# Ordering of the last batch's late value tiles against the score matmuls that share their PSUM banks

A Trainium2 kernel in raw Bass, reviewed for correctness before it was run.

## The reference

~~~python
import numpy as np
import jax
import jax.numpy as jnp
def _softmax(x, axis=-1):
    return jax.nn.softmax(x, axis=axis)
def _gelu(x):
    return jax.nn.gelu(x, approximate=True)
def _silu(x):
    return jax.nn.silu(x)
def _sigmoid(x):
    return jax.nn.sigmoid(x)
def _layernorm(x, axis=-1, eps=1e-05):
    m = jnp.mean(x, axis=axis, keepdims=True)
    v = jnp.var(x, axis=axis, keepdims=True)
    return (x - m) / jnp.sqrt(v + eps)
def _scatter_add(tgt, idx, src, axis=0):
    return tgt.at[idx].add(src)
def _segment_sum(src, seg, n):
    return jax.ops.segment_sum(src, seg, n)
kernel_name = 'mk_decoder_preln_d1_seqx_r2_9893c3'
def setup_inputs(seed: int=0):
    np.random.seed(seed)
    _w = jnp.asarray
    def _rec_inputs():
        import jax
        import jax.numpy as jnp
        _rk = jax.random.key(seed)
        x = 7.22e-05 + 1 * jax.random.normal(jax.random.fold_in(_rk, 1), (8, 512, 512), jnp.float32)
        _lenS = 512 - jax.random.randint(jax.random.fold_in(_rk, 7), (8,), 0, max(1, 512 // 4) + 1, jnp.int32)
        _lenS2 = 512 - jax.random.randint(jax.random.fold_in(_rk, 8), (8,), 0, max(1, 512 // 4) + 1, jnp.int32)
        _ctx_1024P = jax.random.normal(jax.random.fold_in(_rk, 11), (8, 16, 512), jnp.float32)
        _ctx_1024c = jax.random.dirichlet(jax.random.fold_in(_rk, 511), 0.3 * jnp.ones((16,), jnp.float32), (8, 512))
        _ctx_1024t = jnp.einsum('bsk,bkd->bsd', _ctx_1024c, _ctx_1024P)
        _ctx_1024t = _ctx_1024t * jax.lax.rsqrt(jnp.mean(jnp.square(_ctx_1024t)) + 1e-12) * 0.953939
        ctx_1024 = 4.13588e-05 + 0.999923 * (_ctx_1024t + 0.3 * jax.random.normal(jax.random.fold_in(_rk, 611), (8, 512, 512), jnp.float32))
        return (x, ctx_1024)
    x, ctx_1024 = _rec_inputs()
    def _L0_attn_setup():
        import jax, jax.numpy as jnp
        import numpy as np
        key = jax.random.key(seed)
        k1, k2, k3 = jax.random.split(key, 3)
        bs, seqlen, hidden = (2, 1024, 512)
        s, h = (4, 128)
        std = 0.02
        num_layers = 12
        hidden_states = jax.random.normal(k1, (bs, seqlen, hidden), dtype=jnp.float32)
        q_scale = 1.0 / np.sqrt(2.0 * num_layers * h)
        queries = jax.random.normal(k2, (s, h, h * s), dtype=jnp.float32) * std * q_scale
        combiners = jax.random.normal(k3, (s, h * s, h), dtype=jnp.float32) * (std * q_scale)
        return {'hidden_states': hidden_states, 'queries': queries, 'combiners': combiners}
    _L0_attn_all = _L0_attn_setup()
    _L0_attn_in = {k: v for k, v in _L0_attn_all.items() if k in ('queries', 'combiners')}
    del _L0_attn_all
    def _L0_xattn_setup():
        import jax, jax.numpy as jnp
        import numpy as np
        B, S, E, A = (4, 1024, 512, 512)
        key = jax.random.key(seed)
        ks = jax.random.split(key, 6)
        scale = 1.0 / np.sqrt(E)
        return {'query': jax.random.normal(ks[0], (B, S, E), jnp.float32), 'key': jax.random.normal(ks[1], (B, S, E), jnp.float32), 'value': jax.random.normal(ks[2], (B, S, E), jnp.float32), 'Wq': jax.random.normal(ks[3], (E, A), jnp.float32) * scale, 'bq': jnp.zeros((A,), jnp.float32), 'Wk': jax.random.normal(ks[4], (E, A), jnp.float32) * scale, 'bk': jnp.zeros((A,), jnp.float32), 'Wv': jax.random.normal(ks[5], (E, A), jnp.float32) * scale, 'bv': jnp.zeros((A,), jnp.float32)}
    _L0_xattn_all = _L0_xattn_setup()
    _L0_xattn_in = {k: v for k, v in _L0_xattn_all.items() if k in ('Wq', 'bq', 'Wk', 'bk', 'Wv', 'bv')}
    del _L0_xattn_all
    def _L0_ffn_setup():
        import jax, jax.numpy as jnp
        import numpy as np
        B, S, D = (1, 1024, 512)
        F = 704
        E = 16
        K = 2
        CAP_FACTOR = 1.25
        def _mlp(h, wg, wu, wd):
            return jax.nn.silu(h @ wg) * (h @ wu) @ wd
        key = jax.random.key(seed)
        ks = jax.random.split(key, 10)
        sd = 0.02
        return {'x': jax.random.normal(ks[0], (B, S, D), jnp.float32), 'router_w': jax.random.normal(ks[1], (D, E), jnp.float32) * sd, 'router_b': jnp.zeros((E,), jnp.float32), 'w_gate': jax.random.normal(ks[2], (E, D, F), jnp.float32) * sd, 'w_up': jax.random.normal(ks[3], (E, D, F), jnp.float32) * sd, 'w_down': jax.random.normal(ks[4], (E, F, D), jnp.float32) * sd, 'sw_gate': jax.random.normal(ks[5], (D, F), jnp.float32) * sd, 'sw_up': jax.random.normal(ks[6], (D, F), jnp.float32) * sd, 'sw_down': jax.random.normal(ks[7], (F, D), jnp.float32) * sd}
    _L0_ffn_all = _L0_ffn_setup()
    _L0_ffn_in = {k: v for k, v in _L0_ffn_all.items() if k in ('router_w', 'router_b', 'w_gate', 'w_up', 'w_down', 'sw_gate', 'sw_up', 'sw_down')}
    del _L0_ffn_all
    return {'x': x, 'ctx_1024': ctx_1024, 'L0_attn_queries': _L0_attn_in['queries'], 'L0_attn_combiners': _L0_attn_in['combiners'], 'L0_xattn_Wq': _L0_xattn_in['Wq'], 'L0_xattn_bq': _L0_xattn_in['bq'], 'L0_xattn_Wk': _L0_xattn_in['Wk'], 'L0_xattn_bk': _L0_xattn_in['bk'], 'L0_xattn_Wv': _L0_xattn_in['Wv'], 'L0_xattn_bv': _L0_xattn_in['bv'], 'L0_ffn_router_w': _L0_ffn_in['router_w'], 'L0_ffn_router_b': _L0_ffn_in['router_b'], 'L0_ffn_w_gate': _L0_ffn_in['w_gate'], 'L0_ffn_w_up': _L0_ffn_in['w_up'], 'L0_ffn_w_down': _L0_ffn_in['w_down'], 'L0_ffn_sw_gate': _L0_ffn_in['sw_gate'], 'L0_ffn_sw_up': _L0_ffn_in['sw_up'], 'L0_ffn_sw_down': _L0_ffn_in['sw_down']}
def reference(x, ctx_1024, L0_attn_queries, L0_attn_combiners, L0_xattn_Wq, L0_xattn_bq, L0_xattn_Wk, L0_xattn_bk, L0_xattn_Wv, L0_xattn_bv, L0_ffn_router_w, L0_ffn_router_b, L0_ffn_w_gate, L0_ffn_w_up, L0_ffn_w_down, L0_ffn_sw_gate, L0_ffn_sw_up, L0_ffn_sw_down):
    import jax
    import jax.numpy as jnp
    def _L0_attn_ref(hidden_states, queries, combiners):
        import jax, jax.numpy as jnp
        import numpy as np
        s, h, _ = queries.shape
        bs, S, E = hidden_states.shape
        x = hidden_states.reshape(bs, S, s, h)
        qw = queries.reshape(s, h, s, h)
        Q = jnp.einsum('btae,aeqf->qbtaf', x, qw)
        pre = jnp.einsum('qbtaf,buqf->qbtau', Q, x)
        attn = jnp.einsum('qbtau,buqg->abtqg', pre, x)
        attn = attn.reshape(s, bs, S, s * h)
        out = jnp.einsum('abtk,akg->btag', attn, combiners)
        return out.reshape(bs, S, s * h)
    def _L0_xattn_ref(query, key, value, Wq, bq, Wk, bk, Wv, bv):
        import jax, jax.numpy as jnp
        import numpy as np
        B, S, E, A = (4, 1024, 512, 512)
        q = jnp.einsum('bse,ea->bsa', query, Wq) + bq
        k = jnp.einsum('bse,ea->bsa', key, Wk) + bk
        v = jnp.einsum('bse,ea->bsa', value, Wv) + bv
        inv_sqrt_d = 1.0 / jnp.sqrt(jnp.asarray(A, q.dtype))
        scores = jnp.einsum('bqa,bka->bqk', q, k) * inv_sqrt_d
        probs = jax.nn.softmax(scores, axis=-1)
        return jnp.einsum('bqk,bka->bqa', probs, v)
    def _L0_ffn_ref(x, router_w, router_b, w_gate, w_up, w_down, sw_gate, sw_up, sw_down):
        import jax, jax.numpy as jnp
        import numpy as np
        B, S, D = (1, 1024, 512)
        F = 704
        E = 16
        K = 2
        CAP_FACTOR = 1.25
        def _mlp(h, wg, wu, wd):
            return jax.nn.silu(h @ wg) * (h @ wu) @ wd
        b, s, d = x.shape
        N = b * s
        NK = N * K
        C = int(np.ceil(CAP_FACTOR * NK / E))
        x_tokens = x.reshape(N, d)
        logits = x_tokens @ router_w + router_b
        probs = jax.nn.softmax(logits, axis=-1)
        vals, idx = jax.lax.top_k(probs, K)
        vals = vals / (jnp.sum(vals, axis=-1, keepdims=True) + 1e-09)
        idx_flat = idx.reshape(NK)
        vals_flat = vals.reshape(NK)
        oh_e = jax.nn.one_hot(idx_flat, E, dtype=x.dtype)
        pos = (jnp.cumsum(oh_e, axis=0) * oh_e).sum(axis=1) - 1
        within = (pos < C).astype(x.dtype)
        pos_c = jnp.clip(pos, 0, C - 1).astype(jnp.int32)
        token_ids = jnp.arange(NK) // K
        x_pair = x_tokens[token_ids] * within[:, None]
        expert_inputs = jnp.zeros((E, C, d), x.dtype).at[idx_flat, pos_c].add(x_pair)
        expert_outputs = jax.vmap(_mlp)(expert_inputs, w_gate, w_up, w_down)
        gathered = expert_outputs[idx_flat, pos_c] * (vals_flat * within)[:, None]
        output_tokens = gathered.reshape(N, K, d).sum(axis=1)
        return x + _mlp(x, sw_gate, sw_up, sw_down) + output_tokens.reshape(b, s, d)
    x = x + _L0_attn_ref(_layernorm(x, axis=-1), L0_attn_queries, L0_attn_combiners)
    x = x + _L0_xattn_ref(_layernorm(x, axis=-1), ctx_1024, ctx_1024, L0_xattn_Wq, L0_xattn_bq, L0_xattn_Wk, L0_xattn_bk, L0_xattn_Wv, L0_xattn_bv)
    x = x + _L0_ffn_ref(_layernorm(x, axis=-1), L0_ffn_router_w, L0_ffn_router_b, L0_ffn_w_gate, L0_ffn_w_up, L0_ffn_w_down, L0_ffn_sw_gate, L0_ffn_sw_up, L0_ffn_sw_down)
    return x
_drawn_inputs = setup_inputs
def setup_inputs(seed=0):
    import zlib
    import numpy as np
    out = dict(_drawn_inputs(seed))
    spreads = {'L0_xattn_bq': (0.0, 0.41),
     'L0_xattn_bk': (0.0, 0.8),
     'L0_xattn_bv': (0.0, 0.1),
     'L0_ffn_router_b': (0.0, 0.774)}
    factors = {'L0_attn_queries': 3.213,
     'L0_attn_combiners': 3.169,
     'L0_ffn_router_w': 3.258,
     'L0_ffn_w_gate': 3.095,
     'L0_ffn_w_up': 3.024,
     'L0_ffn_w_down': 3.032}
    for name, (base, spread) in spreads.items():
        noise = np.random.default_rng([zlib.crc32(name.encode()), seed]).standard_normal(out[name].shape)
        drawn = base * np.exp(spread * noise) if base else spread * noise
        out[name] = jnp.asarray(drawn.astype(out[name].dtype))
    for name, factor in factors.items():
        out[name] = (out[name] * factor).astype(out[name].dtype)
    return out
~~~

## The kernel before

This version failed with a data race:

~~~text
PsumBankConflict: PSUM bank conflict (core 0): PE WRITE(ps5) and the earlier Activation READ(ps5) both use PSUM bank 5, partitions 0-31, and nothing orders them: the earlier instruction is Activation instruction #369 and engine PE is only synchronized with Activation instructions through #364. Two engines may not access one 2048-byte PSUM bank within the same 32-partition quadrant at the same time, reads included and whether or not their bytes overlap (here partitions 0-127 on Activation and 0-127 on PE): the bank is one single-ported RAM per partition and the hardware does not arbitrate. On trn2 the NEFF runs to completion and NRT reports TRAINIUM_NC_ERROR_TYPE_PSUM_COLLISION (NRT_EXEC_COMPLETED_WITH_ERR, code 1004), a colliding read can return corrupted data and a colliding Activation or DVE write is mostly dropped; measured for every pairing of a PE write, an Activation read or write and a DVE read or write in one block, clean across quadrants and across banks. Order the two with a semaphore wait, or put them on different banks. (neuron-cc's scheduler fences such pairs, in a pass concourse does not run; Tile serializes the accesses to each PSUM bank.)
Prior Instruction I-3651 : ACT Activation wait:S[s_mm_V]>=30 out=[dt.float32r@buffer27_75_set+512:[[2048, 128], [1, 512]]] in=[dt.float32@ps5_set:[[512, 128], [1, 512]], 0, 1, 0] func=ActivationFunctionType.Copy  update:S[s_vh]++1
[cut]
~~~

Parts that the change does not touch are left out, as marked.

~~~python
from contextlib import ExitStack
import concourse.bass as bass
from concourse import mybir
F32 = mybir.dt.float32
F32R = mybir.dt.float32r
BF16 = mybir.dt.bfloat16
I32 = mybir.dt.int32
U32 = mybir.dt.uint32
U16 = mybir.dt.uint16
ALU = mybir.AluOpType
ACT = mybir.ActivationFunctionType
AX_X = mybir.AxisListType.X
P = 128
B, S, D = 8, 512, 512
NT = S // P
NC = D // P
H = NC
N = B * S
E, K, F = 16, 2, 704
CAP = -(-5 * N * K // (4 * E))
ET = CAP // P
NSLOT = E * ET
FC = -(-F // P)
FH = F - (FC - 1) * P
GU = 2 * (FC - 1) + 1
WC = GU + FC
PAD = CAP
EPS = 1e-5
SCALE = float(D) ** -0.5
BANKS = 8
ROWS = 98
XS = 3
# ... lines 33 to 40 left out
def build(nc, a):
    Y = nc.dram_tensor("tokens_normed", (N + PAD, 2 * D), U16, kind="Internal").ap()
    slots = nc.dram_tensor("slots", (E * CAP, 2), F32, kind="Internal").ap()
    with ExitStack() as ctx:
        def sb(name, shape, dt):
            return ctx.enter_context(nc.sbuf_tensor(name, shape, dt))
# ... lines 47 to 51 left out
        shared = {
# ... lines 53 to 55 left out
            "ps": [ctx.enter_context(nc.psum_tensor(f"ps{i}", [P, 512], F32)) for i in range(BANKS)],
# ... lines 57 to 59 left out
def phase1(nc, ctx, a, Y, shared, at):
# ... lines 61 to 63 left out
    def sb(name, shape, dt):
        return ctx.enter_context(nc.sbuf_tensor(name, shape, dt))
    def sem(name):
        return ctx.enter_context(nc.semaphore(name))
    BANK = {"Y1T": (0, 1, 2, 3), "V": (4, 5, 6, 7), "Q": (4, 5, 6, 7), "G": (1,), "YT": (2, 3, 4, 5),
            "T": (6, 7, 0, 1), "SC": (2, 3, 4, 5), "M": (7,), "PT": (0, 1, 2, 3), "A": (5, 6, 7, 0), "PV": (1, 2, 3, 4),
            "W": (5, 6, 7, 0), "KR": (4,), "QB": (2,), "LP": (6,), "LX": (7,), "X": (7,)}
    LATE = {"V1": 1, "V2": 2, "V3": 3}
# ... lines 72 to 77 left out
    s_mm = {k: ctx.enter_context(nc.semaphore(f"s_mm_{k}")) for k in BANK}
    s_ev = {k: ctx.enter_context(nc.semaphore(f"s_ev_{k}")) for k in BANK}
# ... lines 80 to 84 left out
    WH, WL = at(22, [NC, D], F32R), at(26, [NC, D], F32R)
    VWH, VWL = at(30, [NC, D], F32R), at(34, [NC, D], F32R)
    QT = at(0, [H, H, P])
    CT = at(4, [H, H * P])
# ... lines 89 to 105 left out
    G = at(12, [H * P])
    M = at(13, [H * P])
# ... lines 108 to 518 left out
                if b >= 1:
                    key_row_bias()
            if name in LATE:
                residual(LATE[name])
            if name == "Y1T":
                for c in range(NC):
                    dve.wait_ge(s_y1h, NC * b + c + 1)
                    filled(dve, "Y1T", b, c)
                    bank = bank_of("Y1T", b, c)
                    dve.tensor_tensor(y1l[:, c, :], bank[:], y1h[:, c, :].bitcast(F32), ALU.subtract)\
                        .then_inc(s_ev["Y1T"], 1)
            if name == "Q":
                for c in range(NC):
                    dve.wait_ge(s_qh, NC * b + c + 1)
                    filled(dve, "Q", b, c)
                    bank = bank_of("Q", b, c)
                    dve.scalar_tensor_tensor(ql[:, c, :], bank[:], qbias[:, 2 * c:2 * c + 1],
                                               qh[:, c, :].bitcast(F32), ALU.add, ALU.subtract)\
                        .then_inc(s_ev["Q"], 1)
            if name == "SC":
                dve.wait_ge(s_krow, b + 1)
                for t in range(NT):
                    filled(dve, "SC", b, t)
                    bank = bank_of("SC", b, t)
                    link(dve.reduce_max(smax[:, t:t + 1], bank[:], AX_X))
                    link(dve.tensor_tensor(mr[:, t:t + 1], smax[:, t:t + 1], krow[:, t:t + 1], ALU.add))
                    dve.tensor_scalar(nbias[:, t:t + 1], mr[:, t:t + 1], krow[:, t:t + 1], -SCALE,
                                      ALU.subtract, ALU.mult).then_inc(s_nb, 1)
            if name == "PT":
                for c in range(NT):
                    dve.wait_ge(s_ph, NT * b + c + 1)
                    filled(dve, "PT", b, c)
                    bank = bank_of("PT", b, c)
                    dve.tensor_tensor(pl[:, c, :], bank[:], ph[:, c, :].bitcast(F32), ALU.subtract)\
                        .then_inc(s_ev["PT"], 1)
            if name == "PV":
                drained(dve, "SC", b, NT - 1)
                link(dve.reciprocal(rinv[:], rsum[:]))
                for t in range(NT):
                    filled(dve, "PV", b, t)
                    dve.wait_ge(s_xb, NT * b + t + 1)
                    bank = bank_of("PV", b, t)
                    dve.scalar_tensor_tensor(x[b % XS][:, t, :], bank[:], rinv[:, t:t + 1],
                                                   x[b % XS][:, t, :], ALU.mult, ALU.add).then_inc(s_ev["PV"], 1)
            if name == "LN2":
                drained(dve, "PV", b, NT - 1)
                deviations(2, b, s_y2)
            if name == "L1":
                filled(dve, "LX", b)
                bank = bank_of("LX", b)[:, 0:NT * 2 * E].rearrange("p (t m) -> p t m", m=2 * E)
                link(dve.tensor_tensor(lg[:], bank[:, :, 0:E], rb_all[:].unsqueeze(1).to_broadcast([P, NT, E]), ALU.add))
                dve.tensor_tensor(lg[:], bank[:, :, E:2 * E], lg[:], ALU.add).then_inc(s_ev["LX"], 1)
                drained(dve, "LX", b)
                dve.tensor_reduce(lmax[:], lg[:], AX_X, ALU.max, negate=True).then_inc(s_lg, 1)
            if name == "L2":
                dve.wait_ge(s_le, NT * (b + 1))
                link(dve.reciprocal(linv[:], lsum[:]))
                link(dve.tensor_tensor(lg[:], lg[:], linv[:].unsqueeze(2).to_broadcast([P, NT, E]), ALU.mult))
                for t in range(NT):
                    last = dve.max(top[:, t, :], lg[:, t, :])
                link(last)
                for t in range(NT):
                    last = dve.max_index(topi[:, t, :], top[:, t, :], lg[:, t, :])
                link(last)
                link(dve.tensor_copy(eidx[:], topi[:, :, 0:K]))
                for k in range(K):
                    last = dve.tensor_tensor(oh[:, k], iota_e[:].unsqueeze(1).to_broadcast([P, NT, E]),
                                             eidx[:, :, k:k + 1].to_broadcast([P, NT, E]), ALU.is_equal)
                link(last)
                dve.tensor_tensor(picked[:], oh[:, 0], oh[:, 1], ALU.add).then_inc(s_pick, 1)
                link(dve.tensor_tensor(linv[:], top[:, :, 0], top[:, :, 1], ALU.add))
                link(dve.tensor_scalar(linv[:], linv[:], 1e-9, None, ALU.add))
                link(dve.reciprocal(linv[:], linv[:]))
                for k in range(K):
                    last = dve.tensor_tensor(pairs[:, b, k, :, 1], top[:, :, k], linv[:], ALU.mult)
                last.then_inc(s_pair, 1)
            if name == "X":
                filled(dve, "X", b)
                bank = bank_of("X", b, 0)
                for k in range(K):
                    last = dve.tensor_tensor(pos2[:, k], bank[:, 0:NT * E].rearrange("p (t e) -> p t e", e=E),
                                             oh[:, k], ALU.mult)
                last.then_inc(s_ev["X"], 1)
                drained(dve, "X", b)
                link(dve.tensor_reduce(pos[:], pos2[:], AX_X, ALU.add))
                link(dve.tensor_scalar(slot[:], pos[:], float(CAP), float(1 << 16), ALU.is_ge, ALU.mult))
                link(dve.tensor_tensor(slot[:], slot[:], pos[:], ALU.add))
                for k in range(K):
                    last = dve.scalar_tensor_tensor(slot[:, k], eidx[:, :, k], float(CAP), slot[:, k],
                                                    ALU.mult, ALU.add)
                link(last)
                dve.tensor_copy(slot_u[:, b], slot[:]).then_inc(s_pair, 1)
                for t in range(NT):
                    last = dve.tensor_tensor(count[:], count[:], picked[:, t, :], ALU.add)
                    if t < NT - 1:
                        link(last)
                last.then_inc(s_cnt, 1)
                dve.wait_ge(s_cnt, b + 1)
        return step
    def tensor(pe):
        def f32_group(out, pairs):
            for i, (left, right) in enumerate(pairs):
                last = pe.matmul(out, left, right, start=(i == 0), stop=(i == len(pairs) - 1))
            return last
        def transposes(step, b, src, c):
            for t in range(NT):
                last = pe.transpose(bank_of(step, b, c)[:, t * P:(t + 1) * P], src[:, t, c * P:(c + 1) * P],
                                    ident[:])
            last.then_inc(s_mm[step], 1)
        pe.wait_ge(s_const, 8)
        def step(name, b):
            if name == "INIT":
                for j in range(NC):
                    pe.wait_ge(s_wqk[j], 32)
                    for c in range(NC):
                        last = pe.matmul(bank_of("W", b, c)[:], wq_raw[:, j, c * P:(c + 1) * P], wk_raw[:, j, :],
                                         start=(j == 0), stop=(j == NC - 1))
                        if j == NC - 1:
                            last.then_inc(s_mm["W"], 1)
                pe.wait_ge(s_bkb, 1)
                pe.wait_ge(s_small, 16 * 5)
                f32_group(bank_of("KR", b)[:], [(M[:, j * P:(j + 1) * P], wq_raw[:, j, :])
                                                for j in range(NC)]).then_inc(s_mm["KR"], 1)
            if name == "QB":
                drained(pe, "YT", 0, 0)
                bank = bank_of("QB", b)
                for c in range(NC):
                    f32_group(bank[:, 2 * c:2 * c + 2],
                              [(wk_raw[:, j, c * P:(c + 1) * P], bias_col[:, j:j + 2]) for j in range(NC)])
                f32_group(bank[:, 2 * NC:2 * NC + 1], [(M[:, j * P:(j + 1) * P], bias_col[:, j:j + 1])
                                                       for j in range(NC)]).then_inc(s_mm["QB"], 1)
            if name == "V":
                if b == 0:
                    pe.wait_ge(s_wh, NC + 1)
                pe.wait_ge(s_cl, NC * (b + 1))
                drained(pe, "PV", b - 1, 3)
                drained(pe, "A", b, 2)
            if name in LATE:
                drained(pe, "Q", b, LATE[name])
            if name == "V" or name in LATE:
                for t in value_tiles(name, b):
                    cols = slice(t * P, (t + 1) * P)
                    parts = [(ch[:, c, cols], cl[:, c, cols], VWH[:, c, :], VWL[:, c, :]) for c in range(NC)]
                    three_pass(pe, bank_of("V", b, t)[:], parts).then_inc(s_mm["V"], 1)
            if name == "Y1T":
                pe.wait_ge(s_y1, NT * (b + 1))
                if b == 0:
                    drained(pe, "QB", 0)
                for c in range(NC):
                    if c > 0:
                        drained(pe, "PV", b - 1, c - 1)
                    transposes("Y1T", b, y, c)
            if name == "Q":
                drained(pe, "Y1T", b, NC - 1)
                if b == 0:
                    drained(pe, "W", 0, NC - 1)
                for c in range(NC):
                    if b < B - 1 or c == 0:
                        drained(pe, "V", b, c)
                    cols = slice(c * P, (c + 1) * P)
                    parts = [(WH[:, j, cols], WL[:, j, cols], y1h[:, j, :], y1l[:, j, :]) for j in range(NC)]
                    three_pass(pe, bank_of("Q", b, c)[:], parts).then_inc(s_mm["Q"], 1)
            if name == "LP":
                pe.wait_ge(s_tl, NT * (b + 1))
                drained(pe, "LP", b - 1)
                pe.wait_ge(s_rw, 2)
                products = [(rwp[:, c, :], y[:, c, :]) for c in range(NC) for y in (th(b), tl(b))]
                f32_group(bank_of("LP", b)[0:2 * E, :], products).then_inc(s_mm["LP"], 1)
            if name == "LX":
                drained(pe, "LP", b)
                drained(pe, "X", b - 1)
                for t in range(NT):
                    last = pe.transpose(bank_of("LX", b)[:, t * 2 * E:(t + 1) * 2 * E], logits_T[:, t * P:(t + 1) * P],
                                        ident[0:2 * E, 0:2 * E])
                last.then_inc(s_mm["LX"], 1)
            if name == "G":
                pe.wait_ge(s_y0, NT * (b + 1))
                for q in range(H):
                    cols = slice(q * P, (q + 1) * P)
                    last = f32_group(bank_of("G", b)[:, cols], [(y[:, t, cols], y[:, t, cols]) for t in range(NT)])
                last.then_inc(s_mm["G"], 1)
                drained(pe, "Q", b - 1, 1)
                if b == 0:
                    drained(pe, "KR", 0)
                    drained(pe, "W", 0, NC - 1)
                for c in range(NC):
                    transposes("YT", b, y, c)
            if name == "T":
                if b == 0:
                    pe.wait_ge(s_w, 32)
                drained(pe, "Q", b - 1, 3)
                drained(pe, "G", b)
                for q in range(H):
                    pe.matmul(bank_of("T", b, q)[:], G[:, q * P:(q + 1) * P], CT[:, q, :],
                              start=True, stop=True).then_inc(s_mm["T"], 1)
            if name == "SC":
                drained(pe, "Q", b, NC - 1)
                drained(pe, "YT", b + 1, 3)
                for t in range(NT):
                    cols = slice(t * P, (t + 1) * P)
                    three_pass(pe, bank_of("SC", b, t)[:], [(qh[:, c, cols], ql[:, c, cols], ch[:, c, :], cl[:, c, :])
                                                            for c in range(NC)]).then_inc(s_mm["SC"], 1)
            if name == "X":
                pe.wait_ge(s_pick, b + 1)
                drained(pe, "LX", b)
                pe.wait_ge(s_cnt, b)
                for t in range(NT):
                    pairs = [(before[:], picked[:, t, :])] + [(ones[:], picked[:, i, :]) for i in range(t)]
                    last = f32_group(bank_of("X", b)[:, t * E:(t + 1) * E], pairs + [(ones[:], count[:])])
                last.then_inc(s_mm["X"], 1)
            if name == "M":
                drained(pe, "T", b, H - 1)
                for h in range(H):
                    cols = slice(h * P, (h + 1) * P)
                    last = f32_group(bank_of("M", b)[:, cols], [(QT[:, h, q, :], y[:, q, cols]) for q in range(H)])
                last.then_inc(s_mm["M"], 1)
            if name == "PT":
                drained(pe, "SC", b, NT - 1)
                drained(pe, "T", b + 1, 3)
                for c in range(NT):
                    transposes("PT", b, prob, c)
            if name == "A":
                drained(pe, "M", b)
                drained(pe, "YT", b, NC - 1)
                drained(pe, "SC", b - 1, 3)
                for t in range(NT):
                    if t == NT - 1:
                        drained(pe, "PT", b - 1, 0)
                    for h in range(H):
                        cols = slice(h * P, (h + 1) * P)
                        last = pe.matmul(bank_of("A", b, t)[:, cols], yT[:, h, t * P:(t + 1) * P], M[:, cols],
                                         start=True, stop=True)
                    last.then_inc(s_mm["A"], 1)
            if name == "PV":
                drained(pe, "PT", b, NT - 1)
                drained(pe, "V", b, NT - 1)
                for t in range(NT):
                    cols = slice(t * P, (t + 1) * P)
                    three_pass(pe, bank_of("PV", b, t)[:], [(ph[:, c, cols], pl[:, c, cols], vh[:, c, :], vl[:, c, :])
                                                            for c in range(NT)]).then_inc(s_mm["PV"], 1)
        return step
    return {"sync": sync, "gpsimd": gpsimd, "scalar": scalar, "vector": vector, "tensor": tensor,
            "filled": filled, "drained": drained, "s_cl": s_cl, "s_krow": s_krow, "s_xb": s_xb, "s_base": s_base,
            "s_yout": s_yout, "s_out": s_out, "s_scat": s_scat, "s_turn": s_turn, "s_ttop": s_ttop, "s_tlow": s_tlow,
            "s_tl": s_tl, "th": th, "tl": tl}
def phase2(nc, ctx, a, Y, shared, at, attn):
    out = a["out"]
    slot_list, slots = shared["slot_list"], shared["slots"]
    filled, drained = attn["filled"], attn["drained"]
    RING = 22
    RAW = 6
    TMP = 3
    TURN_AT = RAW + 4
    def sem(name):
        return ctx.enter_context(nc.semaphore(name))
    ps = shared["ps"]
    gate_bank = [ps[0], ps[2]]
    up_bank = [ps[1], ps[3]]
    down_bank = [ps[4], ps[5]]
    wraw = [at(i, [D]) for i in range(RAW)]
    wh = [at(6 + 2 * i, [D], F32R) for i in range(RING)]
    wl = [at(7 + 2 * i, [D], F32R) for i in range(RING)]
    xn = at(57, [ET, 2 * D], U16)
    xp = [at(62 + t, [2 * NC, P], U16) for t in range(ET)]
    xh, xl, xw = at(52, [NC, CAP], F32R), at(84, [NC, CAP], F32R), at(84, [NC, CAP])
    hh, hl = at(68, [FC, CAP], F32R), at(75.5, [FC - 1, CAP], F32R)
    silu = [at(row, [512]) for row in (50, 67, 83)]
    ht = [at(row, [512]) for row in (96, 97, 51)]
    ost = at(89, [ET, D])
    IN_PSUM = [ps[6], ps[7]]
    def product_of(u):
        return IN_PSUM[u % 2] if units[u][0] >= B - 1 else ht[u % TMP]
    s_raw = [sem(f"t_raw{i}") for i in range(RAW)]
    s_wh, s_wl = sem("t_wh"), sem("t_wl")
    s_xg, s_xp, s_xtop, s_xlow = sem("t_xg"), sem("t_xp"), sem("t_xtop"), sem("t_xlow")
    s_xh, s_xl = sem("t_xh"), sem("t_xl")
    s_gu, s_silu, s_ht, s_hh, s_hl = sem("t_gu"), sem("t_silu"), sem("t_ht"), sem("t_hh"), sem("t_hl")
    s_down, s_ost = sem("t_down"), sem("t_ost")
    s_list = sem("t_list")
    s_add = [sem(f"t_add{i}") for i in range(ET)]
    groups = [(0, g, NT, g == B - 1) for g in range(B)] + [(1 + e, e, ET, True) for e in range(E)]
    NG = len(groups)
    tiles_of = [tiles for _, _, tiles, _ in groups]
    tiles_before = [sum(tiles_of[:g]) for g in range(NG + 1)]
    gathered = [sum(tiles for job, _, tiles, _ in groups[:g] if job > 0) for g in range(NG + 1)]
    def cuts(g):
        n = tiles_of[g] * P
        return [(0, n)] if n <= 512 else [(0, n // 2), (n // 2, n // 2)]
    units = [(g, c, j) for g in range(NG) for c in range(FC) for j in range(len(cuts(g)))]
    unit_no = {u: n for n, u in enumerate(units)}
    n_chunks = (1 + E) * WC
    FIRST = RING - RAW
    ahead = {"V": [("WEIGHTS", (0, 2))], "Q": [("WEIGHTS", (2, 6)), ("TURN", 0)], "SC": [("WEIGHTS", (6, 8))],
             "PT": [("TOK", 0), ("WEIGHTS", (8, FIRST))]}
    order = []
    for i in range(-1, B):
        steps = [("Y1T", i), ("V", i), ("ST0", i + 1), ("LN0", i + 1), ("INIT", i + 1), ("Q", i), ("G", i + 1),
                 ("T", i + 1), ("WV", i + 1), ("QB", i + 1), ("SC", i), ("M", i + 1), ("PT", i),
                 ("C", i + 1), ("A", i + 1), ("LN1", i + 1), ("PV", i), ("LN2", i)]
        if i == B - 1:
            steps = [("Y1T", i), ("V", i), ("Q", i), ("V1", i), ("SC", i), ("V2", i), ("PT", i), ("V3", i), ("PV", i),
                     ("LN2", i)]
        if i == -1:
            steps.remove(("C", 0))
            steps.insert(steps.index(("WV", 0)), ("C", 0))
            steps.append(("V", 0))
        if i == 0:
            steps.remove(("V", 0))
        for name, b in steps:
            if 0 <= b < (1 if name in ("INIT", "WV", "QB") else B):
                order.append((name, b))
            if i == B - 1:
                order += ahead.get(name, [])
            if (name, b) == ("A", B - 1):
                order.append(("RAW", 0))
    router = {(0, 0): [("LP", 0)], (0, 1): [("LX", 0), ("L1", 0), ("L2", 0)], (0, 3): [("X", 0), ("TOK", 1)],
              (1, 0): [("LP", 1), ("TOK", 2)], (1, 1): [("LX", 1), ("L1", 1), ("L2", 1)], (1, 3): [("X", 1), ("LP", 2)],
              (1, 4): [("LX", 2), ("L1", 2), ("L2", 2)], (2, 0): [("X", 2)]}
    scatter_after = {(0, 4): 0, (1, 4): 1, (2, 1): 2}
    for b in range(3, B):
        router.setdefault((b - 1, 0), []).append(("TOK", b))
        router[b - 1, 2] = [("LP", b)]
        router[b - 1, 3] = [("LX", b), ("L1", b), ("L2", b)]
        router[b - 1, 5] = [("X", b)]
        scatter_after[b - 1, 5] = b
    def ring_slot_free(eng, n):
        if n < 4:
            filled(eng, "A", B - 1, NT - 1)
        elif n < 6:
            eng.wait_ge(attn["s_cl"], NC * B)
        elif n < 8:
            eng.wait_ge(attn["s_out"], 16 * (B - 2))
        elif n < 16:
            filled(eng, "Q", B - 1, NC - 1)
        else:
            for stored in attn["s_yout"]:
                eng.wait_ge(stored, 16 * NT * B // 2)
            if n >= 17:
                eng.wait_ge(s_gu, unit_no[(0, FC - 1, 0)] + 1)
    def split_after(g, step):
        job, _, _, last = groups[g]
        if g == 0 and step == 3:
            return list(range(FIRST, WC))
        if g == 3 and step in range(RING - WC):
            return [WC + step]
        if not last:
            return []
        done = range(GU, WC) if step == "down" else range(2 * step, min(2 * step + 2, GU))
        return [job * WC + i + RING for i in done if job * WC + i + RING < n_chunks]
    def wait_last_use(eng, n):
        job, i = divmod(n, WC)
        g = B - 1 + job
        if i < GU:
            eng.wait_ge(s_gu, unit_no[(g, i // 2, len(cuts(g)) - 1)] + 1)
        else:
            eng.wait_ge(s_down, tiles_before[g + 1])
    def adds_of(g, t):
        return sum(tiles > t for tiles in tiles_of[:g])
    def rows_of(c):
        return P if c < FC - 1 else FH
    def tail(g):
        after = tiles_of[g + 1] if g + 1 < NG and groups[g + 1][0] > 0 else 0
        for t in range(max(tiles_of[g], after)):
            if t < after:
                yield "x", g + 1, t
            if t < tiles_of[g]:
                yield "down", g, t
    def halves_of(t):
        return xw[:, :, t * P:(t + 1) * P].bitcast(U16).rearrange("p c (n two) -> p c n two", two=2)
    def expert_tokens_free(eng, g):
        eng.wait_ge(s_gu, unit_no[(g - 1, FC - 1, len(cuts(g - 1)) - 1)] + 1)
    def sync(sp):
        step = attn["sync"](sp)
        def turn_tokens(g):
            sp.wait_ge(s_xg, 16 * gathered[g + 1])
            if gathered[g]:
                sp.wait_ge(s_xtop, gathered[g])
                sp.wait_ge(s_xlow, gathered[g])
            for t in range(ET):
                sp.dma_start_transpose(xp[t][:], xn[:, t, :]).then_inc(s_xp, 16)
        def load_tokens(g):
            sp.wait_ge(attn["s_ttop"], NT * g)
            sp.wait_ge(attn["s_tlow"], NT * g)
            if g >= 2:
                sp.wait_ge(s_gu, unit_no[(g - 2, FC - 1, 0)] + 1)
            step("TURN", g)
        def load_weights(n):
            if n >= RAW:
                sp.wait_ge(s_wl, n - RAW + 1)
            elif n == 0:
                filled(sp, "M", B - 1)
            job, i = divmod(n, WC)
            sp.dma_start(wraw[n % RAW][:], a["wts"][job, :, i * D:(i + 1) * D]).then_inc(s_raw[n % RAW], 16)
        for name, b in order:
            if name == "RAW":
                for n in range(RAW):
                    load_weights(n)
            elif name == "WEIGHTS":
                for n in range(*b):
                    load_weights(n + RAW)
            else:
# ... lines 920 to 1169 left out
def kernel(x, ctx_1024, L0_attn_queries, L0_attn_combiners, L0_xattn_Wq, L0_xattn_bq, L0_xattn_Wk, L0_xattn_bk,
# ... lines 1171 to 1202 left out
    args = {k: nc.dram_tensor(f"in_{k}", v.shape, F32, kind="ExternalInput").ap() for k, v in arrays.items()}
    args["out"] = nc.dram_tensor("out_tokens", (N + PAD, D), F32, kind="ExternalOutput").ap()
# ... lines 1205 to 1208 left out
~~~

## The change

In the last batch the cross-attention value projection is spread out: tile 0 runs before the queries, and tiles 1 to 3 run as `V1`, `V2` and `V3` between the later steps to fill the tensor engine. Value tile 1 and score tile 3 both live in PSUM bank 5. The change makes the tensor engine wait until value tile 1 has been evacuated before it writes the last score tile of that batch. Other batches and the other score tiles keep their existing order.

~~~diff
--- before.py
+++ after.py
@@ -715,8 +715,10 @@
                 drained(pe, "Q", b, NC - 1)
                 drained(pe, "YT", b + 1, 3)
                 for t in range(NT):
                     cols = slice(t * P, (t + 1) * P)
+                    if (b, t) == (B - 1, NT - 1):
+                        drained(pe, "V", b, 1)
                     three_pass(pe, bank_of("SC", b, t)[:], [(qh[:, c, cols], ql[:, c, cols], ch[:, c, :], cl[:, c, :])
                                                             for c in range(NC)]).then_inc(s_mm["SC"], 1)
             if name == "X":
                 pe.wait_ge(s_pick, b + 1)
~~~

## The check

The check is the build for the chip, then a run in the instruction-level simulator with its race detector on. The run must end, and the outputs must be finite and agree with the reference within bounds. The ways it can end:

A. it passes
B. a data race: two accesses to the same memory (SBUF, PSUM or DRAM) that nothing orders, a PSUM bank conflict among them
C. a semaphore race: a wait that different increments can meet, or an increment or clear that is not ordered with a wait and can change what the wait sees
D. deadlock or hang: instructions wait on each other for ever, whether the build finds the cycle, the simulator stops, or the run times out
E. NaN or inf turns up in an output or on the way
F. wrong values: finite, but they differ from the reference by more than the check allows
G. a read of memory that was never written or still holds another tile's data, or an access out of bounds
H. the build refuses the kernel: no space, an operand or instruction that the hardware rules do not allow, or a check of the builder such as low-precision accumulation
I. the chip stops the program with an error

## The review, before the run

**The reported conflict.** The earlier access waits for `s_mm_V>=30`, which is batch 7, tile 1 (4·7+1+1). `"V": (4, 5, 6, 7)` puts it in ps5, and `"SC": (2, 3, 4, 5)` puts score tile 3 there too. The Trainium skill's PSUM page says two engines on one bank and quadrant must be ordered, reads included. `drained(pe, "V", b, 1)` should wait for 30 evacuations. The DVE residual that posts the 30th must follow the ACT high copy, because it subtracts that copy. That closes the pair.

**Deadlock from the new wait.** ACT runs `Q`, `WEIGHTS (2, 6)`, `V1`, `SC` and DVE runs `Q`, `V1`, `SC`, so the evacuation of tile 1 comes before either engine waits for score tile 3. Weights 2 to 5 need `filled A` or `s_cl >= 32`, plus raw loads queued after `A` of batch 7. None of these depends on score tile 3. No cycle found.

**Other banks of the last batch.**
- Q tile 0 in ps4 waits for value tile 0. Q tiles 1 to 3 in ps5 to ps7 follow `drained(pe, "A", b, 2)`. Safe.
- `V1`, `V2`, `V3` each wait for the Q tile of the same bank. Safe.
- SC tiles 0 to 2 use ps2, ps3, ps4. Y1T was drained before Q, and Q was drained before SC. Safe.
- PT uses ps0 to ps3 after Y1T and SC are drained. PV uses ps1 to ps4 after PT, SC and all of V are drained. Safe.

**vh and vl reuse.** PE waits for PV of batch 6 tile 3 before any V of batch 7, so the old values are no longer read. Safe.

**SBUF arena: the least trusted place.** The late tiles also extend the life of the value weights. `VWH, VWL = at(30, ...), at(34, ...)` occupy rows 30 to 37. The phase 2 ring is `wh = at(6 + 2 * i)`, `wl = at(7 + 2 * i)`, so slots 12 to 15 are exactly rows 30 to 37.

Their guard is `elif n < 16: filled(eng, "Q", B - 1, NC - 1)`. That suffices when all of V precedes Q on PE. Here `V1`, `V2` and `V3` follow Q and still read `VWH[:, c, :], VWL[:, c, :]`.

The order in the last batch is `PT`, `TOK 0`, `WEIGHTS (8, 16)`, `V3`, `PV`. Evacuating PT makes ACT and DVE wait for `s_mm["PT"] >= 32`, which covers `V1` and `V2` because they precede PT on PE. `V3` is issued after the PT transposes, so that count does not cover it.

The writers of slots 12 to 15 then need raw data, the Q count and their own earlier work. No visible wait names V count 32 before those writes. The V3 evacuation, which would supply it, comes after `WEIGHTS (8, 16)` in the same list.

So the write to row 30 and the PE reads of `VWH` by value tile 3 appear unordered. The timing may be benign, but a detector that works from ordering flags it whichever comes first. The earlier run stopped at SC tile 3, before reaching this point. A hidden wait in the weight split or in `TOK 0` is the only escape.

`ch` and `cl` are also read until `V3`. Their rows, and those of `th`/`tl`, are not shown, so the same question stays open there.

**Phase 2 banks.** First uses of ps1 to ps5 after PV depend on hidden code that this change does not touch.

**Numerics, shapes, build.** Only a wait is added. Operands, values and space are unchanged. If the overwrite did land early, value tile 3 would be wrong, but the race detector should speak first.

Chances: A 0.24, B 0.67, C 0.02, D 0.03, E 0.005, F 0.02, G 0.005, H 0.005, I 0.005.

Forecast: B

## The result

The version failed with a data race.

~~~text
RaceCondition: Single-core race (core 0)
WRITE(buffer72_120) without proper synchronization with prior op READ(buffer3_51) which is PE instruction #2319, but this WRITE is only synchronized with PE instructions through #2316.
Prior Instruction I-12901 :  PE Matmult out=[dt.float32@ps7_set:[[512, 128], [1, 512]]] in=[dt.float32r@buffer3_51_set:[[2048, 128], [1, 512]], dt.float32r@buffer26_74_set+384:[[2048, 128], [1, 128]]] start_tensor_calc=False stop_tensor_calc=False tile_size=(128, 128) tile_position=(0, 0) 
Current Instruction I-3711 : ACT Activation wait:S[s_mm_Q]>=32 out=[dt.float32r@buffer72_120_set:[[512, 128], [1, 512]]] in=[dt.float32@buffer54_102_set:[[512, 128], [1, 512]], 0, 1, 0] func=ActivationFunctionType.Copy  update:S[t_wh]++1
~~~

## The repair

A later version passed the same check. Against the failing version:

~~~diff
--- before.py
+++ after.py
@@ -805,19 +805,19 @@
     gathered = [sum(tiles for job, _, tiles, _ in groups[:g] if job > 0) for g in range(NG + 1)]
     def cuts(g):
         n = tiles_of[g] * P
         return [(0, n)] if n <= 512 else [(0, n // 2), (n // 2, n // 2)]
     units = [(g, c, j) for g in range(NG) for c in range(FC) for j in range(len(cuts(g)))]
     unit_no = {u: n for n, u in enumerate(units)}
     n_chunks = (1 + E) * WC
     FIRST = RING - RAW
     ahead = {"V": [("WEIGHTS", (0, 2))], "Q": [("WEIGHTS", (2, 6)), ("TURN", 0)], "SC": [("WEIGHTS", (6, 8))],
-             "PT": [("TOK", 0), ("WEIGHTS", (8, FIRST))]}
+             "V3": [("TOK", 0), ("WEIGHTS", (8, FIRST))]}
     order = []
     for i in range(-1, B):
         steps = [("Y1T", i), ("V", i), ("ST0", i + 1), ("LN0", i + 1), ("INIT", i + 1), ("Q", i), ("G", i + 1),
                  ("T", i + 1), ("WV", i + 1), ("QB", i + 1), ("SC", i), ("M", i + 1), ("PT", i),
                  ("C", i + 1), ("A", i + 1), ("LN1", i + 1), ("PV", i), ("LN2", i)]
         if i == B - 1:
             steps = [("Y1T", i), ("V", i), ("Q", i), ("V1", i), ("SC", i), ("V2", i), ("PT", i), ("V3", i), ("PV", i),
                      ("LN2", i)]
         if i == -1:
@@ -844,20 +844,22 @@
         router[b - 1, 5] = [("X", b)]
         scatter_after[b - 1, 5] = b
     def ring_slot_free(eng, n):
         if n < 4:
             filled(eng, "A", B - 1, NT - 1)
         elif n < 6:
             eng.wait_ge(attn["s_cl"], NC * B)
         elif n < 8:
             eng.wait_ge(attn["s_out"], 16 * (B - 2))
+        elif n < 12:
+            filled(eng, "Q", B - 1, NC - 1)
         elif n < 16:
-            filled(eng, "Q", B - 1, NC - 1)
+            filled(eng, "V", B - 1, NT - 1)
         else:
             for stored in attn["s_yout"]:
                 eng.wait_ge(stored, 16 * NT * B // 2)
             if n >= 17:
                 eng.wait_ge(s_gu, unit_no[(0, FC - 1, 0)] + 1)
     def split_after(g, step):
         job, _, _, last = groups[g]
         if g == 0 and step == 3:
             return list(range(FIRST, WC))
~~~

## Which parts matter

Each of these was run through the same check:

- only the part of the repair at lines 814 to 814 (from `"PT": [("TOK", 0), ("WEIGHTS", (8, FIRST))]}`) of the failing version: passed the check
- only the part of the repair at lines 853 to 854 (from `elif n < 16:`) of the failing version: passed the check

## Why

**The fault.** The phase 2 weight ring is laid over the value weights, and the guard of that part of the ring names the wrong last reader. `VWH, VWL = at(30, [NC, D], F32R), at(34, [NC, D], F32R)` fills rows 30 to 37. The ring is `at(6 + 2 * i, [D], F32R)` for the high parts and `at(7 + 2 * i, [D], F32R)` for the low parts. Slots 12 to 15 therefore take rows 30 to 37, the same bytes.

`ring_slot_free` guards slots 8 to 15 with `elif n < 16: filled(eng, "Q", B - 1, NC - 1)`. For the last batch that is 4·7+3+1 = 32, the `wait:S[s_mm_Q]>=32` of the message. This guard is right for slots 8 to 11, which are rows 22 to 29 and hold `WH` and `WL`, read by the `Q` step. It is wrong for slots 12 to 15, because `V1`, `V2` and `V3` run after `Q` in the last batch and still read `VWH` and `VWL`.

**How the message arises.** The prior read goes to ps7, uses 128 columns at offset 384 and a 512-wide float32r moving operand, and comes late enough that `s_mm_Q>=32` does not cover it. That rules out query tile 3, which shares ps7, and leaves value tile 3 of the last batch, the `V3` step. The write updates `t_wh`, so it fills a high part of the ring.

The read has no offset in its moving operand, so it touches row 30 or row 34, which are slots 12 and 14. Slot 12 comes first in code order. The printed text alone does not choose between them.

In the failing order list, `("WEIGHTS", (8, FIRST))` follows `PT` and precedes `V3`, with `FIRST` = 22 − 6 = 16. On PE, `V3` comes after the `PT` transposes. An engine that has seen `PT` complete knows that `V1` and `V2` are done, but not `V3`. The gap between #2316 and #2319 fits this: the last known instruction would be the end of `PT`, and #2319 an early matmul of `V3`. `three_pass` and the numbering of waits are not shown, so this reading is likely rather than proven.

**The change under test.** The added `drained(pe, "V", b, 1)` concerns ps5. The bank conflict it addressed is no longer the reported error, and it has no part in this race. The lines of this race are the same before and after the change; the earlier run reported the bank conflict first.

**The repair.** It has two parts, and each alone passed.

- Moving `TOK` and `WEIGHTS (8, FIRST)` from after `PT` to after `V3` puts the evacuation of value tile 3 ahead of these ring writes in the order that the engines follow. The earlier message shows ACT waiting on `s_mm_V` in such an evacuation, `>=30` for tile 1. For tile 3 the count is 32, so program order then supplies what the guard lacks.
- Splitting the guard so that `n < 12` keeps `Q` and `n < 16` waits for `filled(eng, "V", B - 1, NT - 1)` names the true last reader.

Either one is a cure, because each puts the write after the completion of the reading matmuls. The guard is the sturdier against this race, since its wait orders the writes after `V3` wherever the order list places the weights; a placement ahead of work that `V3` itself needs, such as the evacuation of `Q`, could instead make the engines wait on each other. With both applied, one is redundant. The new `n < 12` branch only keeps the old wait for slots 8 to 11.

**What stays open.** Whether the overwrite ever lands before the read is not shown. The scalar and split code of phase 2 is left out, so the engine that writes the low parts is not known.

## On a chip

It would be a real hazard: if ACT wrote the ring slot before PE had read the value weights, value tile 3 of the last batch would be computed partly from phase 2 weights and its attention output would be wrong; nothing printed here shows that the chip would stop the run. The Trainium skill's page "Trainium Architecture — The Big Picture" says that engines run in parallel and that unsynchronised access to the same memory is a real hazard. Whether the timing on a chip would ever bring the write forward is not shown.

## The review in hindsight

The review named the cause and chose the right letter. The deciding step was the row arithmetic, "slots 12 to 15 are exactly rows 30 to 37", set against the guard that waits only for `Q`, together with the observation that `V1` to `V3` now follow `Q`.

It then checked which other wait might cover the gap. It found that the count for `PT` covers `V1` and `V2` but not `V3`, since `V3` comes after the transposes on PE. The tool's prior read is a matmul of value tile 3, and its `through #2316` fits that account.

The review also saw that the earlier run had stopped before this place, so that run's silence about SBUF said nothing. Its remaining doubt over the rows of `ch`, `cl`, `th` and `tl` concerned lines left out; the passing runs of each repair part, which leave those rows alone, raised no race there.

## What to carry to other kernels

When work is moved later in a schedule, look up every buffer it reads and every guard that lets another user reuse those bytes; a guard that named the old last reader may now fire too early. Where two layouts share an arena, compute the overlapping rows and check each range against its own last reader, since one wait may be right for half of a range and wrong for the rest. A run that stops at one race shows nothing about the code behind it. A wait on an earlier step of an in-order engine gives no order against what that engine issues after that step.
